# A change to a kernel

A Trainium2 kernel in Tile for eight cores. Each change is traced through the code before it is run; then its result is given, and at the end why.

## The inputs

From the reference program:

~~~python
kernel_name = 'mk_adaln_d1_jaxref_r8_2598e1'
~~~

The reference program's inputs, by name, type and shape, before any split over the cores:

~~~text
L0_attn_x: bfloat16 [16, 256, 256]
L0_attn_w0: bfloat16 [2, 128, 128]
L0_attn_w1: bfloat16 [2, 128, 128]
L0_attn_w2: bfloat16 [2, 128, 128]
L0_attn_W_qkv: bfloat16 [256, 768]
L0_attn_W_lr: bfloat16 [256, 6]
L0_attn_b_lr: bfloat16 [6]
L0_attn_W_proj: bfloat16 [256, 256]
L0_attn_onorm_w: bfloat16 [128]
L0_ffn_gate_w: bfloat16 [64, 256]
L0_ffn_w_gate: bfloat16 [64, 176, 256]
L0_ffn_w_up: bfloat16 [64, 176, 256]
L0_ffn_w_down: bfloat16 [64, 256, 176]
L0_ffn_sh_gate: bfloat16 [352, 256]
L0_ffn_sh_up: bfloat16 [352, 256]
L0_ffn_sh_down: bfloat16 [256, 352]
L0_c: bfloat16 [16, 256]
L0_wmod: bfloat16 [256, 1536]
~~~

## The kernel

This version passes the check below.

~~~python
import concourse.bass as bass
from concourse import mybir
F32 = mybir.dt.float32
BF = mybir.dt.bfloat16
ALU = mybir.AluOpType
ACT = mybir.ActivationFunctionType
AX = mybir.AxisListType
GROUPS = [list(range(8))]
NSA, NSB, NSC = 3.4375, -4.78125, 2.03125
LR0 = -4.600165843963623
KW, EW, DT, SW = 368, 992, 1984, 2240
MESH = ("core_a", "core_b", "hbm")
def dbg(name, ap):
    pass
def input_shard_spec():
    return {
        "L0_attn_x": (MESH, None, None),
        "L0_c": (MESH, None),
        "L0_ffn_w_gate": (MESH, None, None),
        "L0_ffn_w_up": (MESH, None, None),
        "L0_ffn_w_down": (MESH, None, None),
    }
def kernel(tc, ins, outs):
    nc = tc.nc
    V, S, G, T, Y = nc.vector, nc.scalar, nc.gpsimd, nc.tensor, nc.sync
    out = outs[0]
    pid = nc.vector.partition_id()
    from contextlib import ExitStack
    ctx = ExitStack()
    C = ctx.enter_context(tc.sbuf_pool(name="const", bufs=1))
    def ct(shape, dt, name):
        return C.tile(shape, dt, name=name, tag=name)
    xt = ct([128, 4, 256], BF, "xt")
    for b in range(2):
        Y.dma_start(out=xt[64 * b:64 * b + 64], in_=ins["L0_attn_x"][b].rearrange("(i c) d -> c i d", c=64))
    cT = ct([128, 2, 2], BF, "cT")
    for b in range(2):
        S.dma_start(out=cT[:, :, b], in_=ins["L0_c"][b].rearrange("(k p) -> p k", p=128), allow_slow_non_contiguous=True)
    EV = ctx.enter_context(tc.sbuf_pool(name="every", bufs=2))
    wmod = EV.tile([128, 2, 1536], BF, name="wmod", tag="ev", bufs=2)
    S.dma_start(out=wmod[:], in_=ins["L0_wmod"][:, :].rearrange("(k p) m -> p k m", p=128))
    actx = ExitStack()
    W = actx.enter_context(tc.sbuf_pool(name="stage", bufs=1))
    def at(shape, dt, name, bufs=1):
        return W.tile(shape, dt, name=name, tag=name, bufs=bufs)
    wqkv = at([128, 2, 768], BF, "wqkv")
    Y.dma_start(out=wqkv[:], in_=ins["L0_attn_W_qkv"][:, :].rearrange("(k p) m -> p k m", p=128))
    wlr = ct([128, 2, 6], BF, "wlr")
    S.dma_start(out=wlr[:], in_=ins["L0_attn_W_lr"][:, :].rearrange("(k p) m -> p k m", p=128))
    blr = ct([128, 6], BF, "blr")
    S.dma_start(out=blr[:], in_=ins["L0_attn_b_lr"][:].partition_broadcast(128))
    wn = {}
    for w in range(3):
        wn[w] = ct([128, 2, 128], BF, f"w{w}n")
        Y.dma_start(out=wn[w][:], in_=ins[f"L0_attn_w{w}"][:, :, :].rearrange("h p m -> p h m"))
    wp = ct([128, 2, 256], BF, "wp")
    S.dma_start(out=wp[:], in_=ins["L0_attn_W_proj"][:, :].rearrange("(h p) m -> p h m", p=128))
    onw = ct([128, 1], BF, "onw")
    S.dma_start(out=onw[:], in_=ins["L0_attn_onorm_w"][:].unsqueeze(1), allow_slow_non_contiguous=True)
    gwn = ct([64, 256], BF, "gwn")
    S.dma_start(out=gwn[:], in_=ins["L0_ffn_gate_w"][:, :])
    shn = W.tile([128, 2, 3, 256], BF, name="shn")
    for j, src in enumerate(("L0_ffn_sh_gate", "L0_ffn_sh_up")):
        S.dma_start(out=shn[:, j, 0:2], in_=ins[src][0:256, :].rearrange("(r p) d -> p r d", p=128))
        S.dma_start(out=shn[0:96, j, 2], in_=ins[src][256:352, :])
    shdn = W.tile([128, 2, 352], BF, name="shdn")
    S.dma_start(out=shdn[:], in_=ins["L0_ffn_sh_down"][:, :].rearrange("(h p) f -> p h f", p=128))
    idb = ct([128, 128], BF, "idb")
    G.memset(idb[:], 0.0)
    G.affine_select(out=idb[:], in_=idb[:], compare_op=ALU.not_equal, fill=1.0, base=0, pattern=[[-1, 128]], channel_multiplier=1)
    bdo = ct([128, 128], BF, "bdo")
    G.memset(bdo[:], 0.0)
    G.memset(bdo[0:64, 0:64], 1.0)
    G.memset(bdo[64:128, 64:128], 1.0)
    bdof = ct([128, 128], F32, "bdof")
    G.tensor_copy(out=bdof[:], in_=bdo[:])
    mLT = ct([128, 128], BF, "mLT")
    G.memset(mLT[:], 1.0)
    G.affine_select(out=mLT[:], in_=mLT[:], compare_op=ALU.is_gt, fill=0.0, base=0, pattern=[[1, 128]], channel_multiplier=-1)
    mBL = ct([128, 128], BF, "mBL")
    G.memset(mBL[:], 0.0)
    G.memset(mBL[0:64, 64:128], 1.0)
    mLE = ct([128, 128], BF, "mLE")
    G.tensor_tensor(out=mLE[:], in0=bdo[:], in1=mBL[:], op=ALU.add)
    ones = ct([128, 128], BF, "ones")
    G.memset(ones[:], 1.0)
    aI = ct([128, 512], BF, "aI")
    for j in range(4):
        G.tensor_scalar(out=aI[:, j * 128:j * 128 + 128], in0=idb[:], scalar1=NSA, scalar2=None, op0=ALU.mult)
    bI = ct([128, 128], BF, "bI")
    G.tensor_scalar(out=bI[:], in0=idb[:], scalar1=NSB, scalar2=None, op0=ALU.mult)
    half = ct([128, 64], F32, "half")
    G.memset(half[:], 0.5)
    mhalf = ct([128, 64], F32, "mhalf")
    G.memset(mhalf[:], -0.5)
    iota = ct([128, 32], F32, "iota")
    G.iota(out=iota[:], pattern=[[1, 32]], base=0, channel_multiplier=0, allow_small_or_imprecise_dtypes=True)
    mask4 = ct([128, 4], F32, "mask4")
    G.memset(mask4[:], 0.0)
    for j in range(4):
        G.memset(mask4[32 * j:32 * j + 32, j:j + 1], 1.0)
    ltab = ct([128, 8, 8], F32, "ltab")
    G.memset(ltab[:], 0.0)
    for r in range(8):
        if r:
            G.memset(ltab[:, r, 0:r], 1.0)
    modb = ct([128, 6, 256], F32, "modb")
    qkvT, qkn, LL, Kst = {}, {}, {}, {}
    lr = ct([128, 4, 2, 3], F32, "lr")
    x1 = ct([128, 4, 256], F32, "x1")
    h2 = ct([128, 4, 256], BF, "h2")
    h2T = ct([128, 2, 512], BF, "h2T")
    lg = ct([128, 4, 64], F32, "lg")
    sel = ct([128, 4, 64], BF, "sel")
    mx = ct([128, 4, 8], F32, "mx")
    K = actx.enter_context(tc.sbuf_pool(name="work", bufs=1))
    def wt(shape, dt, name, bufs=1):
        return K.tile(shape, dt, name=name, tag=name, bufs=bufs)
    pctx = ExitStack()
    PS = pctx.enter_context(tc.psum_pool(name="psA", bufs=1))
    def pG(name):
        return PS.tile([128, 3, 128], F32, name=name, tag="G", bufs=4)
    def pS(shape, dt, name):
        return PS.tile(shape, dt, name=name, tag="S", bufs=1)
    def pO_(shape, dt, name):
        return PS.tile(shape, dt, name=name, tag="O", bufs=1)
    def pC(shape, dt, name):
        return PS.tile(shape, dt, name=name, tag="C", bufs=2)
    def mm(o, l, r, start=True, stop=True):
        T.matmul(o, l, r, start=start, stop=stop, skip_group_check=True)
    cs = ct([128, 2, 2], F32, "cs")
    S.activation(out=cs[:], in_=cT[:], func=ACT.Sigmoid)
    cf = ct([128, 2, 2], F32, "cf")
    V.tensor_tensor(out=cf[:], in0=cs[:], in1=cT[:], op=ALU.mult)
    chl = [ct([128, 2, 2], BF, "chi"), ct([128, 2, 2], BF, "clo")]
    V.tensor_copy(out=chl[0][:], in_=cf[:])
    V.tensor_tensor(out=chl[1][:], in0=cf[:], in1=chl[0][:], op=ALU.subtract)
    csb = K.tile([128, 2, 2, 128], BF, name="csb", tag="sqq", bufs=1)
    for q in range(2):
        for b in range(2):
            V.tensor_copy(out=csb[:, q, :, 64 * b:64 * b + 64], in_=chl[q][:, :, b:b + 1].to_broadcast([128, 2, 64]))
    for j in range(3):
        pm = pS([128, 512], F32, "pm")
        for q in range(2):
            for k in range(2):
                mm(pm[:], csb[:, q, k, :], wmod[:, k, 512 * j:512 * j + 512], start=(q + k == 0), stop=(q + k == 2))
        S.copy(out=modb[:, 2 * j:2 * j + 2, :].rearrange("p a b -> p (a b)"), in_=pm[:])
    for j in (1, 4):
        V.tensor_scalar(out=modb[:, j], in0=modb[:, j], scalar1=1.0, scalar2=None, op0=ALU.add)
    sgn = K.tile([128, 256], F32, name="sgn", tag="t0", bufs=1)
    for j in (2, 5):
        V.tensor_scalar(out=sgn[:], in0=modb[:, j], scalar1=0.0, scalar2=2.0, op0=ALU.is_ge, op1=ALU.mult)
        V.scalar_tensor_tensor(out=modb[:, j], in0=modb[:, j], scalar=-1.0, in1=modb[:, j], op0=ALU.mult, op1=ALU.max)
        V.tensor_scalar(out=modb[:, j], in0=modb[:, j], scalar1=0.25, scalar2=None, op0=ALU.max)
        V.scalar_tensor_tensor(out=modb[:, j], in0=sgn[:], scalar=-1.0, in1=modb[:, j], op0=ALU.add, op1=ALU.mult)
    def layernorm(src, sh, sc, out_ap, tag, lo=None, E=None):
        st = wt([128, 6], F32, "st", 2)
        V.bn_stats(out=st[:], in_=src)
        mv = wt([128, 2], F32, "mv", 2)
        V.bn_aggr(out=mv[:], in_=st[:])
        ve = wt([128, 1], F32, "ve", 2)
        V.tensor_scalar(out=ve[:], in0=mv[:, 1:2], scalar1=1e-5, scalar2=None, op0=ALU.add)
        rs = wt([128, 1], F32, "rs", 2)
        G.tensor_tensor(out=rs[:], in0=ve[:], in1=mhalf[:, 0:1], op=ALU.pow)
        z = wt([128, 256], F32, "z", 2)
        V.tensor_scalar(out=z[:], in0=src, scalar1=mv[:, 0:1], scalar2=rs[:, 0:1], op0=ALU.subtract, op1=ALU.mult)
        if lo is None:
            V.tensor_tensor(out=z[:], in0=z[:], in1=modb[:, sc], op=ALU.mult)
            V.tensor_tensor(out=out_ap, in0=z[:], in1=modb[:, sh], op=ALU.add)
        else:
            E.tensor_tensor(out=z[:], in0=z[:], in1=modb[:, sc], op=ALU.mult)
            E.tensor_tensor(out=z[:], in0=z[:], in1=modb[:, sh], op=ALU.add)
            S.copy(out=out_ap, in_=z[:])
            E.tensor_tensor(out=lo, in0=z[:], in1=out_ap, op=ALU.subtract)
    R = wt([128, 2, 2, 3, 128], BF, "R", bufs=3)
    pw = pS([128, 2, 128], BF, "pw")
    for h in range(2):
        T.transpose(pw[:, h], wn[1][:, h, :], idb[:])
    for b in range(2):
        G.tensor_copy(out=R[:, :, b, 0], in_=wn[0][:])
        G.tensor_copy(out=R[:, :, b, 1], in_=wn[2][:])
        V.tensor_copy(out=R[:, :, b, 2], in_=pw[:])
    V.tensor_scalar(out=wp[:], in0=wp[:], scalar1=onw[:, 0:1], scalar2=None, op0=ALU.mult)
    wl2 = ct([128, 2, 2, 3], BF, "wl2")
    bl2 = ct([128, 2, 3], F32, "bl2")
    wv = wlr[:].rearrange("p k (i h) -> p k h i", h=2)
    bv = blr[:].rearrange("p (i h) -> p h i", h=2)
    for k in range(2):
        V.tensor_copy(out=wl2[:, k, :, 0:2], in_=wv[:, k, :, 0:3:2])
        V.tensor_copy(out=wl2[:, k, :, 2:3], in_=wv[:, k, :, 1:2])
    V.tensor_scalar(out=bl2[:, :, 0:2], in0=bv[:, :, 0:3:2], scalar1=LR0, scalar2=None, op0=ALU.add)
    V.tensor_scalar(out=bl2[:, :, 2:3], in0=bv[:, :, 1:2], scalar1=LR0, scalar2=None, op0=ALU.add)
    h1T = at([128, 2, 512], BF, "h1T")
    def stageA(ci):
        h1 = wt([128, 256], BF, "h1", 2)
        layernorm(xt[:, ci], 0, 1, h1[:], "l1")
        pt = pS([128, 2, 128], BF, "pt")
        for k in range(2):
            T.transpose(pt[:, k], h1[:, 128 * k:128 * k + 128], idb[:])
        S.copy(out=h1T[:, :, 128 * ci:128 * ci + 128], in_=pt[:])
        pl = pS([128, 6], F32, "pl")
        for k in range(2):
            mm(pl[:], h1T[:, k, 128 * ci:128 * ci + 128], wl2[:, k].rearrange("p h i -> p (h i)"), start=(k == 0), stop=(k == 1))
        V.tensor_tensor(out=lr[:, ci].rearrange("p h i -> p (h i)"), in0=pl[:], in1=bl2[:].rearrange("p h i -> p (h i)"), op=ALU.add)
    Kbuf = [at([128, 2, 3, 128], BF, f"Kst{q}") for q in range(2)]
    for q in range(2):
        G.memset(Kbuf[q][:], 0.0)
    def stageB(ci):
        qkvT[ci] = at([128, 6, 128], BF, "qkvT", 3)
        qkn[ci] = at([128, 6, 128], BF, "qkn", 2)
        LL[ci] = at([128, 2, 3, 128], BF, "LL", 2)
        Kst[ci] = Kbuf[ci % 2]
        pq = [pS([128, 4, 128], F32, "pq0"), pS([128, 2, 128], F32, "pq1")]
        sg = wt([128, 6, 128], F32, "sgq")
        for p, a, b in ((pq[0], 0, 4), (pq[1], 4, 6)):
            for k in range(2):
                mm(p[:].rearrange("p a b -> p (a b)"), h1T[:, k, 128 * ci:128 * ci + 128], wqkv[:, k, 128 * a:128 * b], start=(k == 0), stop=(k == 1))
            S.activation(out=sg[:, a:b], in_=p[:], func=ACT.Sigmoid)
        qk = qkn[ci]
        V.tensor_tensor(out=sg[:, 0:4], in0=pq[0][:], in1=sg[:, 0:4], op=ALU.mult)
        V.tensor_tensor(out=qk[:, 4:6], in0=pq[1][:], in1=sg[:, 4:6], op=ALU.mult)
        sq = wt([128, 4, 128], F32, "sqq")
        G.tensor_tensor(out=sq[:], in0=sg[:, 0:4], in1=sg[:, 0:4], op=ALU.mult)
        n = wt([128, 4], F32, "qn", 2)
        V.reduce_sum(out=n[:], in_=sq[:], axis=AX.X)
        G.tensor_tensor(out=n[:], in0=n[:], in1=half[:, 0:4], op=ALU.pow)
        V.tensor_scalar(out=n[:], in0=n[:], scalar1=1e-5, scalar2=None, op0=ALU.add)
        V.reciprocal(out=n[:], in_=n[:])
        V.tensor_tensor(out=qk[:, 0:4], in0=sg[:, 0:4], in1=n[:].unsqueeze(2).to_broadcast([128, 4, 128]), op=ALU.mult)
        pt = pS([128, 6, 128], BF, "pt6")
        for j in range(6):
            T.transpose(pt[:, j], qk[:, j], idb[:])
        S.copy(out=qkvT[ci][:], in_=pt[:])
        pg = pS([128, 4, 128], F32, "pgs")
        for j in range(4):
            mm(pg[:, j], qkvT[ci][:, 2 + j], qkvT[ci][:, 2 + j])
        for b in range(2):
            sl = slice(64 * b, 64 * b + 64)
            S.copy(out=Kst[ci][sl, :, 0:2, sl], in_=pg[sl, 0:2, sl].unsqueeze(2).to_broadcast([64, 2, 2, 64]))
            S.copy(out=Kst[ci][sl, :, 2, sl], in_=pg[sl, 2:4, sl])
    def stageB2(ci):
        for h in range(2):
            dg = wt([128, 3, 128], BF, "dg")
            G.tensor_tensor(out=dg[:], in0=idb[:].unsqueeze(1).to_broadcast([128, 3, 128]),
                            in1=lr[:, ci, h].unsqueeze(2).to_broadcast([128, 3, 128]), op=ALU.mult)
            pll = pS([128, 3, 128], F32, "pll")
            mm(pll[:].rearrange("p a b -> p (a b)"), bdo[:], dg[:].rearrange("p a b -> p (a b)"))
            for j in range(3):
                S.activation(out=LL[ci][:, h, j], in_=pll[:, j], func=ACT.Copy, scale=lr[:, ci, h, j:j + 1])
    stageA(0)
    stageB(0)
    for ci in range(1, 4):
        stageA(ci)
    lrf = lr[:].rearrange("p a b c -> p (a b c)")
    S.activation(out=lrf, in_=lrf, func=ACT.Softplus)
    stageB2(0)
    def norms(h, Rt, scl):
        sq = wt([128, 2, 3, 128], BF, "sqn", 2)
        V.tensor_tensor(out=sq[:], in0=Rt[:, h], in1=Rt[:, h], op=ALU.mult)
        pn = pC([128, 4], F32, "pn")
        for i in range(2):
            for b in range(2):
                mm(pn[:, 2 * i + b:2 * i + b + 1], sq[:, b, i, :], ones[:, 0:1])
        n6 = wt([128, 6], F32, "nn6", 2)
        V.reduce_sum(out=n6[:, 4:6], in_=sq[:, :, 2], axis=AX.X)
        if scl is None:
            V.tensor_copy(out=n6[:, 0:4], in_=pn[:])
        else:
            V.tensor_tensor(out=n6[:, 0:4], in0=pn[:], in1=scl, op=ALU.mult)
        return n6
    w0n = ct([128, 2, 6], F32, "w0n")
    for h in range(2):
        n6 = norms(h, R, None)
        G.tensor_tensor(out=w0n[:, h], in0=n6[:], in1=half[:, 0:6], op=ALU.pow)
    def flat(ap):
        return ap.rearrange("p a b -> p (a b)")
    def step(ci, R, sig):
        D = {}
        st = [dict(), dict()]
        for h in range(2):
            d = st[h]
            kT = qkvT[ci][:, 2 + h]
            vT = qkvT[ci][:, 4 + h]
            if sig is not None:
                vs = wt([128, 128], BF, f"vTs{h}")
                V.tensor_tensor(out=vs[:].rearrange("p (b c) -> p b c", b=2), in0=vT.rearrange("p (b c) -> p b c", b=2),
                                in1=sig[h]["s"][:, 4:6].unsqueeze(2).to_broadcast([128, 2, 64]), op=ALU.mult)
                vT = vs[:]
            pg = pG("pg")
            d["pg"] = pg
            for i in range(3):
                for b in range(2):
                    mm(pg[:, i, 64 * b:64 * b + 64], R[:, h, b, i], (vT if i == 2 else kT)[:, 64 * b:64 * b + 64])
        for h in range(2):
            d = st[h]
            pg = d["pg"]
            s = wt([128, 128], BF, f"s{h}")
            gh = wt([128, 2, 128], BF, f"gh{h}")
            if sig is None:
                S.activation(out=s[:], in_=pg[:, 0], func=ACT.Sigmoid)
                V.tensor_copy(out=gh[:], in_=pg[:, 0:2])
            else:
                for b in range(2):
                    S.activation(out=s[:, 64 * b:64 * b + 64], in_=pg[:, 0, 64 * b:64 * b + 64], func=ACT.Sigmoid, scale=sig[h]["s"][:, b:b + 1])
                V.tensor_tensor(out=gh[:].rearrange("p i (b c) -> p (i b) c", b=2), in0=pg[:, 0:2].rearrange("p i (b c) -> p (i b) c", b=2),
                                in1=sig[h]["s"][:, 0:4].unsqueeze(2).to_broadcast([128, 4, 64]), op=ALU.mult)
            dhh = wt([128, 128], BF, f"dhh{h}")
            V.tensor_tensor(out=dhh[:], in0=pg[:, 2], in1=gh[:, 1], op=ALU.mult)
            sgm = wt([128, 128], BF, f"sgm{h}")
            V.tensor_tensor(out=sgm[:], in0=gh[:, 0], in1=s[:], op=ALU.mult)
            T3 = wt([128, 3, 128], BF, f"T3{h}")
            V.tensor_tensor(out=T3[:, 1], in0=pg[:, 2], in1=sgm[:], op=ALU.mult)
            V.tensor_tensor(out=T3[:, 2], in0=sgm[:], in1=gh[:, 1], op=ALU.mult)
            u = wt([128, 128], BF, f"u{h}")
            V.scalar_tensor_tensor(out=u[:], in0=s[:], scalar=-1.0, in1=sgm[:], op0=ALU.add, op1=ALU.mult)
            V.tensor_tensor(out=u[:], in0=s[:], in1=u[:], op=ALU.subtract)
            V.tensor_tensor(out=T3[:, 0], in0=dhh[:], in1=u[:], op=ALU.mult)
            pGr = pG("pGr")
            for j in range(3):
                mm(pGr[:, j], T3[:, j], T3[:, j])
            Kd = wt([128, 3, 128], BF, f"Kd{h}")
            V.tensor_tensor(out=Kd[:], in0=pGr[:], in1=LL[ci][:, h], op=ALU.mult)
            d["T3"], d["Kd"] = T3, Kd
            pr = wt([128, 3, 128], BF, f"pr{h}")
            V.tensor_tensor(out=pr[:], in0=Kd[:], in1=Kst[ci][:, h], op=ALU.mult)
            ptr = pC([128, 8], F32, "ptr")
            for j in range(3):
                mm(ptr[:, j:j + 1], pr[:, j], ones[:, 0:1])
            tr = wt([128, 3], F32, f"tr{h}")
            V.tensor_copy(out=tr[:], in_=ptr[:, 0:3])
            mm(ptr[:, 4:7], bdof[:], tr[:])
            n3 = wt([128, 3], F32, f"n3{h}")
            V.tensor_scalar(out=n3[:], in0=ptr[:, 4:7], scalar1=0.0, scalar2=None, op0=ALU.max)
            G.tensor_tensor(out=n3[:], in0=n3[:], in1=half[:, 0:3], op=ALU.pow)
            V.tensor_scalar(out=n3[:], in0=n3[:], scalar1=1e-7, scalar2=None, op0=ALU.add)
            inv = wt([128, 3], F32, f"inv{h}")
            V.reciprocal(out=inv[:], in_=n3[:])
            i2 = wt([128, 3], F32, f"i2{h}")
            V.tensor_tensor(out=i2[:], in0=inv[:], in1=inv[:], op=ALU.mult)
            d["inv"], d["i2"] = inv, i2
            ku = [Kst[ci][:, h, 0], Kst[ci][:, h, 1], Kd[:, 2]]
            kv = [Kd[:, 0], Kd[:, 1], Kst[ci][:, h, 2]]
            pMT = pG("pMT")
            for j in range(3):
                mm(pMT[:, j], ku[j], kv[j])
            pM = pG("pM")
            for j in range(3):
                mm(pM[:, j], kv[j], ku[j])
            MT = wt([128, 3, 128], BF, f"MT{h}")
            cM = wt([128, 3, 128], BF, f"cM{h}")
            for j in range(3):
                S.activation(out=MT[:, j], in_=pMT[:, j], func=ACT.Copy, scale=i2[:, j:j + 1])
            V.scalar_tensor_tensor(out=cM[:], in0=pM[:], scalar=NSC, in1=i2[:].unsqueeze(2).to_broadcast([128, 3, 128]), op0=ALU.mult, op1=ALU.mult)
            d["MT"], d["cM"] = MT, cM
        for h in range(2):
            d = st[h]
            T3 = d["T3"]
            if sig is None:
                Ts = T3
            else:
                Ts = wt([128, 2, 128], BF, f"T3s{h}")
                G.tensor_tensor(out=Ts[:].rearrange("p i (b c) -> p (i b) c", b=2), in0=T3[:, 0:2].rearrange("p i (b c) -> p (i b) c", b=2),
                                in1=sig[h]["inv"][:, 0:4].unsqueeze(2).to_broadcast([128, 4, 64]), op=ALU.mult)
            pN = pC([128, 3, 128], BF, "pN")
            for j in range(3):
                T.transpose(pN[:, j], (T3 if j == 2 else Ts)[:, j], idb[:])
            dn = wt([128, 3, 128], BF, f"dn{h}")
            for j in range(3):
                S.activation(out=dn[:, j], in_=pN[:, j], func=ACT.Copy, scale=lr[:, ci, h, j:j + 1])
            d["dn"] = dn
        def cp(h, dst, src, sc=None):
            if sc is None:
                S.copy(out=dst, in_=src)
            else:
                S.activation(out=dst, in_=src, func=ACT.Copy, scale=sc)
        for h in range(2):
            d = st[h]
            pP = pG("pP")
            mm(flat(pP[:]), idb[:], aI[:, 0:384], start=True, stop=False)
            for j in range(3):
                mm(pP[:, j], d["MT"][:, j], bI[:], start=False, stop=False)
                mm(pP[:, j], d["MT"][:, j], d["cM"][:, j], start=False, stop=True)
            d["Pm"] = wt([128, 3, 128], BF, f"Pm{h}")
            cp(h, d["Pm"][:], pP[:])
        for h in range(2):
            d = st[h]
            pL = pG("pL")
            for j in range(3):
                mm(pL[:, j], d["Pm"][:, j], d["MT"][:, j])
            d["L1"] = K.tile([128, 3, 128], BF, name=f"L1{h}", tag=f"T3{h}", bufs=1)
            cp(h, d["L1"][:], pL[:])
        for h in range(2):
            d = st[h]
            pNT = pG("pNT")
            for j in range(3):
                mm(pNT[:, j], d["Pm"][:, j], d["L1"][:, j])
            d["NT"] = K.tile([128, 3, 128], BF, name=f"NT{h}", tag=f"Kd{h}", bufs=1)
            cp(h, d["NT"][:], pNT[:], NSC)
        def vfill(p, h, l):
            mm(flat(p[:, 0:2]), l, flat(st[h]["dn"][:, 0:2]), start=True, stop=False)
            mm(p[:, 2], l, qkn[ci][:, 4 + h], start=False, stop=False)
        def Vv(h, j):
            return st[h]["dn"][:, j] if j < 2 else qkn[ci][:, 4 + h]
        def Uu(h, j):
            return qkn[ci][:, 2 + h] if j < 2 else st[h]["dn"][:, 2]
        for h in range(2):
            d = st[h]
            pW = pG("pW")
            vfill(pW, h, bI[:])
            for j in range(3):
                mm(pW[:, j], d["NT"][:, j], Vv(h, j), start=False)
            d["W1"] = K.tile([128, 3, 128], BF, name=f"W1{h}", tag=f"cM{h}", bufs=1)
            cp(h, d["W1"][:], pW[:], 1.0 / NSC)
        for h in range(2):
            d = st[h]
            pTV = pG("pTV")
            vfill(pTV, h, aI[:, 0:128])
            for j in range(3):
                mm(pTV[:, j], d["NT"][:, j], d["W1"][:, j], start=False)
            d["TV"] = K.tile([128, 3, 128], BF, name=f"TV{h}", tag=f"MT{h}", bufs=1)
            cp(h, d["TV"][:], pTV[:])
        for h in range(2):
            d = st[h]
            pPU = pG("pPU")
            for j in range(3):
                mm(pPU[:, j], d["Pm"][:, j], Uu(h, j))
            d["PU"] = K.tile([128, 3, 128], BF, name=f"PU{h}", tag=f"pr{h}", bufs=1)
            V.tensor_tensor(out=d["PU"][:], in0=pPU[:], in1=d["inv"][:].unsqueeze(2).to_broadcast([128, 3, 128]), op=ALU.mult)
        Rn = wt([128, 2, 2, 3, 128], BF, "R", bufs=3)
        new = []
        for h in range(2):
            d = st[h]
            if sig is not None:
                R1s = wt([128, 2, 128], BF, f"R1s{h}")
                G.tensor_tensor(out=R1s[:], in0=R[:, h, :, 2], in1=sig[h]["s"][:, 4:6].unsqueeze(2).to_broadcast([128, 2, 128]), op=ALU.mult)
            for b in range(2):
                pX = pG("pX")
                mm(flat(pX[:, 0:2]), idb[:], flat(R[:, h, b, 0:2]), start=True, stop=False)
                mm(pX[:, 2], idb[:], R[:, h, b, 2] if sig is None else R1s[:, b], start=False, stop=False)
                sl = slice(64 * b, 64 * b + 64)
                for j in range(3):
                    l, r = (d["PU"], d["TV"]) if j < 2 else (d["TV"], d["PU"])
                    mm(pX[:, j], l[sl, j], r[sl, j], start=False)
                if b == 0:
                    S.copy(out=Rn[:, h, b], in_=pX[:])
                else:
                    V.tensor_copy(out=Rn[:, h, b], in_=pX[:])
        for h in range(2):
            n6 = norms(h, Rn, None if sig is None else sig[h]["sq"][:])
            G.tensor_tensor(out=n6[:], in0=n6[:], in1=half[:, 0:6], op=ALU.pow)
            V.tensor_scalar(out=n6[:], in0=n6[:], scalar1=1e-5, scalar2=None, op0=ALU.add)
            V.reciprocal(out=n6[:], in_=n6[:])
            sn = wt([128, 6], F32, f"sig{h}", bufs=3)
            V.tensor_tensor(out=sn[:], in0=n6[:], in1=w0n[:, h] if sig is None else sig[h]["w0s"][:], op=ALU.mult)
            nw = {"s": sn}
            if ci < 3:
                for nm, sh in (("inv", 4), ("sq", 4), ("w0s", 6)):
                    nw[nm] = wt([128, sh], F32, f"{nm}s{h}", bufs=2)
                V.reciprocal(out=nw["inv"][:], in_=sn[:, 0:4])
                G.tensor_tensor(out=nw["sq"][:], in0=sn[:, 0:4], in1=sn[:, 0:4], op=ALU.mult)
                G.tensor_tensor(out=nw["w0s"][:, 0:4], in0=w0n[:, h, 0:4], in1=sn[:, 0:4], op=ALU.mult)
                G.tensor_copy(out=nw["w0s"][:, 4:6], in_=w0n[:, h, 4:6])
            new.append(nw)
        return Rn, new
    posm = ct([128, 4, 64], F32, "posm")
    wq = ct([128, 4, 64], BF, "wq")
    def perm_out(ap):
        return ap.rearrange("t (p r i) -> t r p i", p=4, r=8)
    def nat_in(ap):
        return ap.rearrange("t (r p i) -> t r p i", r=8, p=4)
    def opath(ci, R, sig):
        E = V if ci == 3 else G
        s = wt([128, 2, 128], BF, "os")
        gh = wt([128, 2, 2, 128], BF, "ogh")
        sT = wt([128, 2, 128], BF, "osT")
        po = pO_([128, 2, 2, 128], F32, "po")
        for h in range(2):
            for i in range(2):
                for b in range(2):
                    mm(po[:, h, i, 64 * b:64 * b + 64], R[:, h, b, i], qkvT[ci][:, h, 64 * b:64 * b + 64])
        for h in range(2):
            V.tensor_tensor(out=gh[:, h].rearrange("p i (b c) -> p (i b) c", b=2), in0=po[:, h].rearrange("p i (b c) -> p (i b) c", b=2),
                            in1=sig[h]["s"][:, 0:4].unsqueeze(2).to_broadcast([128, 4, 64]), op=ALU.mult)
        S.activation(out=s[:], in_=gh[:, :, 0], func=ACT.Sigmoid)
        V.tensor_tensor(out=sT[:], in0=gh[:, :, 0], in1=gh[:, :, 1], op=ALU.mult)
        V.tensor_tensor(out=sT[:], in0=sT[:], in1=s[:], op=ALU.mult)
        pw = pO_([128, 2, 2, 128], BF, "pw1")
        for b in range(2):
            for h in range(2):
                T.transpose(pw[:, h, b], R[:, h, b, 2], idb[:])
        w1 = wt([128, 2, 2, 128], BF, "w1nat")
        S.copy(out=w1[:], in_=pw[:])
        po2 = pO_([128, 2, 128], F32, "po2")
        for h in range(2):
            for b in range(2):
                mm(po2[:, h, 64 * b:64 * b + 64], w1[:, h, b], sT[:, h, 64 * b:64 * b + 64])
        oT = wt([128, 2, 128], BF, "oT")
        for h in range(2):
            V.tensor_tensor(out=oT[:, h].rearrange("p (b c) -> p b c", b=2), in0=po2[:, h].rearrange("p (b c) -> p b c", b=2),
                            in1=sig[h]["s"][:, 4:6].unsqueeze(2).to_broadcast([128, 2, 64]), op=ALU.mult)
        osq = wt([128, 2, 128], BF, "osq")
        V.tensor_tensor(out=osq[:], in0=oT[:], in1=oT[:], op=ALU.mult)
        pms = pO_([128, 2], F32, "pms")
        for h in range(2):
            mm(pms[:, h:h + 1], osq[:, h], ones[:, 0:1])
        rs = wt([128, 2], F32, "ors", 2)
        V.tensor_scalar(out=rs[:], in0=pms[:], scalar1=1.0 / 128, scalar2=1e-5, op0=ALU.mult, op1=ALU.add)
        G.tensor_tensor(out=rs[:], in0=rs[:], in1=mhalf[:, 0:2], op=ALU.pow)
        pa = pO_([128, 2, 256], F32, "pa")
        for h in range(2):
            mm(pa[:, h], oT[:, h], wp[:, h, :])
        t0 = wt([128, 256], F32, "t0")
        S.activation(out=t0[:], in_=pa[:, 0], func=ACT.Copy, scale=rs[:, 0:1])
        V.scalar_tensor_tensor(out=t0[:], in0=pa[:, 1], scalar=rs[:, 1:2], in1=t0[:], op0=ALU.mult, op1=ALU.add)
        E.tensor_tensor(out=t0[:], in0=t0[:], in1=modb[:, 2], op=ALU.mult)
        E.tensor_tensor(out=x1[:, ci], in0=t0[:], in1=xt[:, ci], op=ALU.add)
        lo = wt([128, 256], BF, "h2lo")
        layernorm(x1[:, ci], 3, 4, h2[:, ci], "l2", lo=lo[:], E=E)
        pt = pO_([128, 4, 128], BF, "pt4")
        for k in range(2):
            T.transpose(pt[:, k], h2[:, ci, 128 * k:128 * k + 128], idb[:])
            T.transpose(pt[:, 2 + k], lo[:, 128 * k:128 * k + 128], idb[:])
        V.tensor_copy(out=h2T[:, :, 128 * ci:128 * ci + 128], in_=pt[:, 0:2])
        loT = wt([128, 2, 128], BF, "loT")
        S.copy(out=loT[:], in_=pt[:, 2:4])
        pl = pO_([128, 64], F32, "plg")
        for k in range(2):
            mm(pl[:], h2T[:, k, 128 * ci:128 * ci + 128], gwT[:, k, :], start=(k == 0), stop=False)
        for k in range(2):
            mm(pl[:], loT[:, k, :], gwT[:, k, :], start=False, stop=(k == 1))
        V.tensor_copy(out=lg[:, ci], in_=pl[:])
        V.max(out=mx[:, ci], in_=lg[:, ci])
        m6 = wt([128, 8], F32, "m6", 2)
        V.tensor_copy(out=m6[:, 0:6], in_=mx[:, ci, 0:6])
        V.tensor_copy(out=m6[:, 6:7], in_=mx[:, ci, 0:1])
        V.tensor_copy(out=m6[:, 7:8], in_=mx[:, ci, 0:1])
        rep = wt([128, 64], F32, "rep")
        V.match_replace(out=rep[:], in_to_replace=m6[:], in_values=lg[:, ci], imm_value=-3.0e38)
        V.tensor_tensor(out=sel[:, ci], in0=rep[:], in1=lg[:, ci], op=ALU.not_equal)
        pp = pO_([128, 64], F32, "pp")
        mm(pp[:], mLT[:], sel[:, ci])
        posf = wt([128, 64], F32, "posf")
        V.scalar_tensor_tensor(out=posf[:], in0=pp[:], scalar=1.0, in1=sel[:, ci], op0=ALU.add, op1=ALU.mult)
        V.tensor_scalar(out=perm_out(posm[:, ci]), in0=nat_in(posf[:]), scalar1=-1.0, scalar2=None, op0=ALU.add)
    gwT = ct([128, 2, 64], BF, "gwT")
    pgw = pS([128, 2, 64], BF, "pgw")
    for k in range(2):
        T.transpose(pgw[:, k], gwn[:, 128 * k:128 * k + 128], idb[0:64, 0:64])
    V.tensor_copy(out=gwT[:], in_=pgw[:])
    every = {}
    shT = ct([128, 2, 2, 352], BF, "shT")
    shdT = ct([128, 3, 256], BF, "shdT")
    wl = {}
    def load_pair(p):
        wgn = at([128, 2, 256], BF, "wgn", 2)
        wun = at([128, 2, 256], BF, "wun", 2)
        wgt = at([48, 2, 256], BF, "wgt", 2)
        wut = at([48, 2, 256], BF, "wut", 2)
        wdn = at([128, 2, 2, 176], BF, "wdn", 2)
        es = slice(2 * p, 2 * p + 2)
        for src, full, tail in (("L0_ffn_w_gate", wgn, wgt), ("L0_ffn_w_up", wun, wut)):
            Y.dma_start(out=full[:], in_=ins[src][es, 0:128, :].rearrange("e f d -> f e d"))
            Y.dma_start(out=tail[:], in_=ins[src][es, 128:176, :].rearrange("e f d -> f e d"))
        for h in range(2):
            Y.dma_start(out=wdn[:, h], in_=ins["L0_ffn_w_down"][es, 128 * h:128 * h + 128, :].rearrange("e p f -> p e f"))
        wl[p] = (wgn, wun, wgt, wut, wdn)
    def prep_pair(p, pp_):
        wgn, wun, wgt, wut, wdn = wl[p]
        stg = C.tile([128, SW], BF, name=f"stg{p}", tag="stg", bufs=4)
        G.memset(stg[:, DT:DT + 256], 0.0)
        for i in range(2):
            for k in range(2):
                G.memset(stg[:, EW * i + KW * k + 304:EW * i + KW * k + 320], 0.0)
        for i in range(2):
            e = i
            ea = stg[:, EW * i:EW * i + EW]
            pe = pp_([128, 960], BF, "pe")
            for k in range(2):
                ks = slice(128 * k, 128 * k + 128)
                b0 = 352 * k
                T.transpose(pe[:, b0:b0 + 128], wgn[:, e, ks], idb[:])
                T.transpose(pe[:, b0 + 128:b0 + 256], wun[:, e, ks], idb[:])
                t0, t1 = (wgt, wut) if i == 0 else (wut, wgt)
                T.transpose(pe[:, b0 + 256:b0 + 304], t0[:, e, ks], idb[0:48, 0:48])
                T.transpose(pe[:, b0 + 304:b0 + 352], t1[:, e, ks], idb[0:48, 0:48])
                T.transpose(pe[:, 704 + 128 * k:832 + 128 * k], wdn[:, k, e, 0:128], idb[:])
            cpy = V.tensor_copy if i == 0 else S.copy
            cpy(out=ea[:, 0:2 * KW].rearrange("p (k f) -> p k f", k=2)[:, :, 0:304], in_=pe[:, 0:704].rearrange("p (k f) -> p k f", k=2)[:, :, 0:304])
            cpy(out=ea[:, 0:2 * KW].rearrange("p (k f) -> p k f", k=2)[:, :, 320:368], in_=pe[:, 0:704].rearrange("p (k f) -> p k f", k=2)[:, :, 304:352])
            cpy(out=ea[:, 2 * KW:EW], in_=pe[:, 704:960])
            pdt = pp_([128, 256], BF, "pdt")
            for k in range(2):
                T.transpose(pdt[64 * i:64 * i + 48, 128 * k:128 * k + 128], wdn[:, k, e, 128:176], idb[:])
            V.tensor_copy(out=stg[64 * i:64 * i + 48, DT:DT + 256], in_=pdt[64 * i:64 * i + 48, :])
        stgs[p] = stg
    stgs = {}
    def bcast(p, pool, tag, bufs):
        every[p] = pool.tile([128, 8, SW], BF, name=f"every{p}", tag=tag, bufs=bufs)
        with tc.collective(replica_groups=GROUPS, shared_outs=[every[p][:]], sems=1) as cc:
            (recv,) = cc.sems
            inc = cc.remote_dma_broadcast_einops(every[p][:], stgs[p][:], remote_sem=recv, repeat="R p f -> S p R f")
            cc.wait_inc(recv, inc, acquire=[every[p][:]])
    def prep_shared():
        for j in range(2):
            pe = pO_([128, 704], BF, "psh")
            for k in range(2):
                for r in range(3):
                    n = 128 if r < 2 else 96
                    T.transpose(pe[:, 352 * k + 128 * r:352 * k + 128 * r + n], shn[0:n, j, r, 128 * k:128 * k + 128], idb[0:n, 0:n])
            V.tensor_copy(out=shT[:, j].rearrange("p a b -> p (a b)"), in_=pe[:])
        pe = pO_([128, 3, 256], BF, "pshd")
        for r in range(3):
            n = 128 if r < 2 else 96
            for k in range(2):
                T.transpose(pe[0:n, r, 128 * k:128 * k + 128], shdn[:, k, 128 * r:128 * r + n], idb[:])
        V.tensor_copy(out=shdT[:, 0:2], in_=pe[:, 0:2])
        V.tensor_copy(out=shdT[0:96, 2], in_=pe[0:96, 2])
    load_pair(0)
    load_pair(1)
    prep_pair(0, pO_)
    load_pair(2)
    bcast(0, EV, "ev", 2)
    states = []
    sig = None
    for ci in range(4):
        if ci < 3:
            with tc.high_priority(19800):
                stageB(ci + 1)
                stageB2(ci + 1)
        if ci > 0:
            with tc.high_priority(19920):
                opath(ci - 1, *states[ci - 1])
        with tc.high_priority(20000):
            R, sig = step(ci, R, sig)
        states.append((R, sig))
        if ci == 0:
            prep_pair(1, pO_)
            load_pair(3)
            prep_shared()
            bcast(1, EV, "ev", 2)
        if ci == 2:
            prep_pair(2, pS)
            prep_pair(3, pS)
    opath(3, *states[3])
    dbg("x1", x1[:])
    gp = pS([128, 4, 64], F32, "gp")
    for ci in range(4):
        for cj in range(4):
            mm(gp[:, ci], (mLT if cj == ci else mLE if cj < ci else mBL)[:], sel[:, cj], start=(cj == 0), stop=(cj == 3))
    pc = pO_([128, 64], F32, "pc")
    for ci in range(4):
        mm(pc[:], ones[:], sel[:, ci], start=(ci == 0), stop=(ci == 3))
    cnt = ct([128, 64], F32, "cnt")
    V.tensor_copy(out=cnt[:], in_=pc[:])
    gpos = K.tile([128, 4, 64], F32, name="gpos", tag="z", bufs=2)
    V.tensor_copy(out=gpos[:], in_=gp[:])
    call = ct([128, 8, 64], F32, "call")
    with tc.collective(replica_groups=GROUPS, shared_outs=[call[:]], sems=1) as cc:
        (recv,) = cc.sems
        inc = cc.remote_dma_broadcast_einops(call[:], cnt[:], remote_sem=recv, repeat="R p f -> S p R f")
        cc.wait_inc(recv, inc, acquire=[call[:]])
    nmx = ct([128, 4], F32, "nmx")
    V.tensor_scalar(out=nmx[:], in0=mx[:, :, 0], scalar1=-1.0, scalar2=None, op0=ALU.mult)
    Z = ct([128, 4], F32, "Z")
    ex = K.tile([128, 4, 64], F32, name="ex", tag="z", bufs=2)
    for ci in range(4):
        S.activation(out=ex[:, ci], in_=lg[:, ci], func=ACT.Exp, bias=nmx[:, ci:ci + 1], accum_out=Z[:, ci:ci + 1])
    V.tensor_tensor(out=ex[:], in0=ex[:], in1=sel[:], op=ALU.mult)
    sm = ct([128, 4], F32, "sm")
    V.reduce_sum(out=sm[:], in_=ex[:], axis=AX.X)
    V.scalar_tensor_tensor(out=sm[:], in0=Z[:], scalar=1e-20, in1=sm[:], op0=ALU.mult, op1=ALU.add)
    V.reciprocal(out=sm[:], in_=sm[:])
    t8 = K.tile([128, 8, 64], F32, name="t8", tag="sqq", bufs=1)
    lrow = ct([128, 8], F32, "lrow")
    V.tensor_copy(out=lrow[:], in_=ltab[:].rearrange("p a b -> p (a b)")[:, bass.ds(pid * 8, 8)])
    V.tensor_tensor(out=t8[:], in0=call[:], in1=lrow[:].unsqueeze(2).to_broadcast([128, 8, 64]), op=ALU.mult)
    base = ct([128, 64], F32, "base")
    V.reduce_sum(out=base[:], in_=t8[:].rearrange("p r e -> p e r"), axis=AX.X)
    V.tensor_tensor(out=gpos[:], in0=gpos[:], in1=base[:].unsqueeze(1).to_broadcast([128, 4, 64]), op=ALU.add)
    V.scalar_tensor_tensor(out=ex[:], in0=gpos[:], scalar=768.0, in1=ex[:], op0=ALU.is_lt, op1=ALU.mult)
    for ci in range(4):
        V.tensor_scalar(out=perm_out(wq[:, ci]), in0=nat_in(ex[:, ci]), scalar1=sm[:, ci:ci + 1], scalar2=None, op0=ALU.mult)
    dbg("lg", lg[:])
    dbg("wq", wq[:])
    pctx.close()
    actx.close()
    MP = ctx.enter_context(tc.sbuf_pool(name="moe", bufs=1, reuse_waits="tile"))
    def mt(shape, dt, name):
        return MP.tile(shape, dt, name=name, tag=name)
    def mw(shape, dt, name, bufs=2):
        return MP.tile(shape, dt, name=name, tag=name, bufs=bufs)
    bcast(2, MP, "ev2", 1)
    PM = ctx.enter_context(tc.psum_pool(name="psM", bufs=1, reuse_waits="tile"))
    y0 = PM.tile([128, 2, 256], F32, name="y0", tag="y0", bufs=1)
    y1 = PM.tile([128, 2, 256], F32, name="y1", tag="y1", bufs=1)
    yy = [y0, y1]
    def pB(shape, dt, name):
        return PM.tile(shape, dt, name=name, tag="B", bufs=6)
    hsT = mt([128, 3, 512], BF, "hsT")
    for r in range(3):
        n = 128 if r < 2 else 96
        pgm = pB([128, 512], F32, "pgm")
        pum = pB([128, 512], F32, "pum")
        for j, p in ((0, pgm), (1, pum)):
            for k in range(2):
                mm(p[0:n], shT[:, j, k, 128 * r:128 * r + n], h2T[:, k, :], start=(k == 0), stop=(k == 1))
        sl = mw([128, 512], BF, "shs")
        S.activation(out=sl[0:n], in_=pgm[0:n], func=ACT.Silu)
        V.tensor_tensor(out=hsT[0:n, r], in0=pum[0:n], in1=sl[0:n], op=ALU.mult)
    for ci in range(4):
        for r in range(3):
            n = 128 if r < 2 else 96
            mm(yy[ci // 2][:, ci % 2], hsT[0:n, r, 128 * ci:128 * ci + 128], shdT[0:n, r, :],
               start=(ci % 2 == 0 and r == 0), stop=False)
    hTt = [mt([128, 4, 128], BF, f"hTt{q}") for q in range(2)]
    for q in range(2):
        G.memset(hTt[q][:], 0.0)
    st = {}
    def moeA(gp_):
        Sg = mw([128, 4, 8, 32], BF, "Sg", 2)
        V.tensor_tensor(out=Sg[:], in0=posm[:, :, 8 * gp_:8 * gp_ + 8].unsqueeze(3).to_broadcast([128, 4, 8, 32]),
                        in1=iota[:].unsqueeze(1).unsqueeze(1).to_broadcast([128, 4, 8, 32]), op=ALU.is_equal)
        xg = mw([128, 2, 4, 256], BF, "xg", 2)
        for hf in range(2):
            for c2 in range(2):
                px = pB([128, 2, 256], F32, "px")
                for q in range(2):
                    ci = 2 * c2 + q
                    mm(px[:, q], h2[:, ci, 128 * hf:128 * hf + 128], Sg[:, ci].rearrange("t e s -> t (e s)"))
                (S.copy if hf == 0 else V.tensor_copy)(out=xg[:, hf, 2 * c2:2 * c2 + 2], in_=px[:])
        for g in (2 * gp_, 2 * gp_ + 1):
            st[g] = dict(xg=xg, Sg=Sg, o=128 * (g % 2))
    def moeT(g):
        d = st[g]
        o = 4 * (g % 2)
        Sw = mw([128, 4, 4, 32], BF, "Sw", 2)
        G.tensor_tensor(out=Sw[:], in0=d["Sg"][:, :, o:o + 4, :], in1=wq[:, :, 4 * g:4 * g + 4].unsqueeze(3).to_broadcast([128, 4, 4, 32]), op=ALU.mult)
        ST = mw([128, 4, 128], BF, "ST", 2)
        ps = pB([128, 4, 128], BF, "pst")
        for ci in range(4):
            T.transpose(ps[:, ci], Sw[:, ci].rearrange("t e s -> t (e s)"), idb[:])
        V.tensor_copy(out=ST[:], in_=ps[:])
        d["ST"] = ST
    def wcols(g, j):
        Rk, i = 2 * (g % 4) + j // 2, j % 2
        return every[g // 4][:, Rk, EW * i:EW * i + EW]
    def moeB(g):
        d = st[g]
        xv = d["xg"][:, :, :, d["o"]:d["o"] + 128].rearrange("p k c (e s) -> p k c e s", e=4)
        pg0 = pB([128, 4, 128], F32, "pg0")
        pu0 = pB([128, 4, 128], F32, "pu0")
        ptl = pB([128, 4, 128], F32, "ptl")
        for o, c0, m in ((pg0, 0, 128), (pu0, 128, 128), (ptl, 256, 112)):
            for j in range(4):
                for k in range(2):
                    mm(o[0:m, j].rearrange("p (c s) -> p c s", c=4), wcols(g, j)[:, KW * k + c0:KW * k + c0 + m], xv[:, k, :, j, :], start=(k == 0), stop=(k == 1))
        sg0 = mw([128, 4, 128], BF, "sg0")
        S.activation(out=sg0[:], in_=pg0[:], func=ACT.Silu)
        hT0 = mw([128, 4, 128], BF, "hT0")
        V.tensor_tensor(out=hT0[:], in0=pu0[:], in1=sg0[:], op=ALU.mult)
        sgt = mw([128, 4, 128], BF, "sgt")
        ht = hTt[g % 2]
        for i in range(2):
            a, b = (0, 64) if i == 0 else (64, 0)
            js = slice(i, 4, 2)
            S.activation(out=sgt[a:a + 48, js], in_=ptl[a:a + 48, js], func=ACT.Silu)
            V.tensor_tensor(out=ht[a:a + 48, js], in0=ptl[b:b + 48, js], in1=sgt[a:a + 48, js], op=ALU.mult)
        d["hT0"], d["ht"] = hT0, ht
    def moeC(g):
        d = st[g]
        Og = mw([128, 4, 256], BF, "Og", 2)
        for c2 in range(2):
            pO = pB([128, 2, 256], F32, "pO")
            for cc_ in range(2):
                ci = 2 * c2 + cc_
                for kk in range(2):
                    for j in range(4):
                        o = pO[32 * j:32 * j + 32, cc_]
                        if kk == 0:
                            mm(o, d["hT0"][:, j, 32 * ci:32 * ci + 32], wcols(g, j)[:, 2 * KW:EW], start=True, stop=False)
                        else:
                            mm(o, d["ht"][:, j, 32 * ci:32 * ci + 32], every[g // 4][:, 2 * (g % 4) + j // 2, DT:DT + 256], start=False, stop=True)
            (S.copy if c2 == 0 else V.tensor_copy)(out=Og[:, 2 * c2:2 * c2 + 2], in_=pO[:])
        for ci in range(4):
            mm(yy[ci // 2][:, ci % 2], d["ST"][:, ci, :], Og[:, ci, :], start=False, stop=(g == 15))
    moeA(0)
    for g in range(16):
        if g == 5:
            bcast(3, EV, "ev", 2)
        if g % 2 == 1 and g < 15:
            moeA((g + 1) // 2)
        moeB(g)
        moeT(g)
        if g > 0:
            moeC(g - 1)
    moeC(15)
    fin = mt([128, 4, 256], BF, "fin")
    tmp = mt([128, 4, 256], F32, "tmp")
    ov = out[:, :, :].rearrange("(r b) (i c) d -> b i c r d", b=2, c=64)
    fall2 = EV.tile([128, 2, 8, 512], BF, name="fall", tag="ev", bufs=2)
    for c2 in range(2):
        V.tensor_tensor(out=tmp[:, 2 * c2:2 * c2 + 2], in0=yy[c2][:], in1=modb[:, 5].unsqueeze(1).to_broadcast([128, 2, 256]), op=ALU.mult)
        V.tensor_tensor(out=fin[:, 2 * c2:2 * c2 + 2], in0=tmp[:, 2 * c2:2 * c2 + 2], in1=x1[:, 2 * c2:2 * c2 + 2], op=ALU.add)
        fall = fall2[:, c2]
        with tc.collective(replica_groups=GROUPS, shared_outs=[fall], sems=1) as cc:
            (recv,) = cc.sems
            inc = cc.remote_dma_broadcast_einops(fall, fin[:, 2 * c2:2 * c2 + 2].rearrange("p a b -> p (a b)"), remote_sem=recv, repeat="R p f -> S p R f")
            cc.wait_inc(recv, inc, acquire=[fall])
        for i in range(2):
            for b in range(2):
                e = Y if b == 0 else S
                e.dma_start(out=ov[b, 2 * c2 + i], in_=fall[64 * b:64 * b + 64, :, 256 * i:256 * i + 256])
    ctx.close()
~~~

## The check

Each version is built for the chip and then run in the instruction-level simulator with its race detector on. The run must end, and the outputs must be finite and agree with the reference within bounds. A version can fail by a data race, a semaphore race, a deadlock, NaN or inf, wrong values, a read of memory that it has not written, or a refusal by the build. The simulator fills memory that was never written with NaN and refuses most reads of bytes that still belong to an earlier tile. Tile gives a tile its slot at its first write; tiles of one tag take their slots in the order in which the code first writes them, while other ready work may be reordered; a deadlock over slots is found when the kernel is built.

## Change 1, to the kernel above

~~~diff
--- before.py
+++ after.py
@@ -254,9 +254,7 @@
     lrf = lr[:].rearrange("p a b c -> p (a b c)")
     S.activation(out=lrf, in_=lrf, func=ACT.Softplus)
     stageB2(0)
-    def norms(h, Rt, scl):
-        sq = wt([128, 2, 3, 128], BF, "sqn", 2)
-        V.tensor_tensor(out=sq[:], in0=Rt[:, h], in1=Rt[:, h], op=ALU.mult)
+    def norms(h, sq, scl):
         pn = pC([128, 4], F32, "pn")
         for i in range(2):
             for b in range(2):
@@ -270,7 +268,9 @@
         return n6
     w0n = ct([128, 2, 6], F32, "w0n")
     for h in range(2):
-        n6 = norms(h, R, None)
+        sq = wt([128, 2, 3, 128], BF, f"sqn{h}")
+        V.tensor_tensor(out=sq[:], in0=R[:, h], in1=R[:, h], op=ALU.mult)
+        n6 = norms(h, sq, None)
         G.tensor_tensor(out=w0n[:, h], in0=n6[:], in1=half[:, 0:6], op=ALU.pow)
     def flat(ap):
         return ap.rearrange("p a b -> p (a b)")
@@ -323,15 +323,11 @@
             d["T3"], d["Kd"] = T3, Kd
             pr = wt([128, 3, 128], BF, f"pr{h}")
             V.tensor_tensor(out=pr[:], in0=Kd[:], in1=Kst[ci][:, h], op=ALU.mult)
-            ptr = pC([128, 8], F32, "ptr")
-            for j in range(3):
-                mm(ptr[:, j:j + 1], pr[:, j], ones[:, 0:1])
-            tr = wt([128, 3], F32, f"tr{h}")
-            V.tensor_copy(out=tr[:], in_=ptr[:, 0:3])
-            mm(ptr[:, 4:7], bdof[:], tr[:])
+            ptr = pC([128, 3, 128], F32, "ptr")
+            mm(flat(ptr[:]), bdo[:], flat(pr[:]))
             n3 = wt([128, 3], F32, f"n3{h}")
-            V.tensor_scalar(out=n3[:], in0=ptr[:, 4:7], scalar1=0.0, scalar2=None, op0=ALU.max)
-            G.tensor_tensor(out=n3[:], in0=n3[:], in1=half[:, 0:3], op=ALU.pow)
+            V.reduce_sum(out=n3[:], in_=ptr[:], axis=AX.X)
+            G.tensor_scalar(out=n3[:], in0=n3[:], scalar1=0.0, scalar2=0.5, op0=ALU.max, op1=ALU.pow)
             V.tensor_scalar(out=n3[:], in0=n3[:], scalar1=1e-7, scalar2=None, op0=ALU.add)
             inv = wt([128, 3], F32, f"inv{h}")
             V.reciprocal(out=inv[:], in_=n3[:])
@@ -405,6 +401,13 @@
             return qkn[ci][:, 2 + h] if j < 2 else st[h]["dn"][:, 2]
         for h in range(2):
             d = st[h]
+            pPU = pG("pPU")
+            for j in range(3):
+                mm(pPU[:, j], d["Pm"][:, j], Uu(h, j))
+            d["PU"] = K.tile([128, 3, 128], BF, name=f"PU{h}", tag=f"pr{h}", bufs=1)
+            V.tensor_tensor(out=d["PU"][:], in0=pPU[:], in1=d["inv"][:].unsqueeze(2).to_broadcast([128, 3, 128]), op=ALU.mult)
+        for h in range(2):
+            d = st[h]
             pW = pG("pW")
             vfill(pW, h, bI[:])
             for j in range(3):
@@ -419,15 +422,9 @@
                 mm(pTV[:, j], d["NT"][:, j], d["W1"][:, j], start=False)
             d["TV"] = K.tile([128, 3, 128], BF, name=f"TV{h}", tag=f"MT{h}", bufs=1)
             cp(h, d["TV"][:], pTV[:])
-        for h in range(2):
-            d = st[h]
-            pPU = pG("pPU")
-            for j in range(3):
-                mm(pPU[:, j], d["Pm"][:, j], Uu(h, j))
-            d["PU"] = K.tile([128, 3, 128], BF, name=f"PU{h}", tag=f"pr{h}", bufs=1)
-            V.tensor_tensor(out=d["PU"][:], in0=pPU[:], in1=d["inv"][:].unsqueeze(2).to_broadcast([128, 3, 128]), op=ALU.mult)
         Rn = wt([128, 2, 2, 3, 128], BF, "R", bufs=3)
         new = []
+        sqs = {}
         for h in range(2):
             d = st[h]
             if sig is not None:
@@ -442,11 +439,11 @@
                     l, r = (d["PU"], d["TV"]) if j < 2 else (d["TV"], d["PU"])
                     mm(pX[:, j], l[sl, j], r[sl, j], start=False)
                 if b == 0:
-                    S.copy(out=Rn[:, h, b], in_=pX[:])
-                else:
-                    V.tensor_copy(out=Rn[:, h, b], in_=pX[:])
-        for h in range(2):
-            n6 = norms(h, Rn, None if sig is None else sig[h]["sq"][:])
+                    sqs[h] = wt([128, 2, 3, 128], BF, f"sqn{h}")
+                S.activation(out=sqs[h][:, b], in_=pX[:], func=ACT.Square)
+                V.tensor_copy(out=Rn[:, h, b], in_=pX[:])
+        for h in range(2):
+            n6 = norms(h, sqs[h], None if sig is None else sig[h]["sq"][:])
             G.tensor_tensor(out=n6[:], in0=n6[:], in1=half[:, 0:6], op=ALU.pow)
             V.tensor_scalar(out=n6[:], in0=n6[:], scalar1=1e-5, scalar2=None, op0=ALU.add)
             V.reciprocal(out=n6[:], in_=n6[:])
~~~

### Trace

1. The diff, hunk by hunk.
- `norms(h, sq, scl)` now takes the squares as an argument; its own `sqn` tile (tag `sqn`, 2 buffers) and multiply go.
- The `w0n` loop makes `sq` under tags `sqn0`/`sqn1`, one buffer each, and multiplies `R[:, h]` by itself.
- In `step`, `ptr` grows to `[128, 3, 128]` F32 in tag `C`. One matmul with `bdo` replaces three matmuls with `ones`, the `tr` copy and the `bdof` matmul. `n3` comes from `V.reduce_sum`, then a GpSimd `tensor_scalar` with max and pow.
- The `pPU`/`PU` loop moves from after `pTV` to before `pW` (PSUM tag `G`, SBUF tag `pr{h}`).
- `sqs[h]` is filled by a ScalarE `Square` of `pX`, and VectorE makes both `Rn` copies.

2. `norms`: does every name in it still resolve? It reads `sq[:, b, i, :]` and `sq[:, :, 2]`. In the first call `sq` is `[128, 2, 3, 128]` with `b` in dim 1, since `R[:, h]` has the shape `[b, 3, 128]`. That matches the old layout. In `step` the call passes `sqs[h]` of the same shape, and `sqs = {}` is set before the loop. Both calls have three arguments, so the names close.

3. Space of the new tags. Old: one tag of 2 × 1536 bytes per partition. New: two tags of 1 × 1536 bytes. The sum is equal, and the `tr0`/`tr1` tags vanish. SBUF does not grow.

4. Slots of `sqn{h}`. Writes to `sqn0` come in the order: the `w0n` loop, then steps 0, 1, 2, 3. Each next write needs the previous tile's readers finished: four `pn` matmuls and one `reduce_sum`, all in the previous `norms(0, ...)`. Do those readers need anything made by the next step? They need a `C` slot for `pn` and an `n6` buffer (`nn6`, 2). Neither depends on the new `sqn0` tile, so no cycle forms. The same holds for `sqn1`.

5. Is `sqs[h]` wholly written before it is read? At `b = 0` the tile is created and `sqs[h][:, 0]` is written with 3 × 128 columns. At `b = 1`, `sqs[h][:, 1]` is written and no new tile is made, because the `wt` call sits under `if b == 0`. The readers are in the following `for h` loop, so both halves are covered. The `S.activation` and `V.tensor_copy` stand outside the `if`, so `Rn[:, h, 0]` and `Rn[:, h, 1]` are both written.

6. `ptr` shape and bank. 3 × 128 × 4 = 1536 bytes fits one 2048-byte bank, and `flat` gives 384 columns, under 512. Tag `C` already holds one bank per slot, so the eight banks (G 4, S 1, O 1, C 2) stand. `flat` is defined ahead of `step`. Both operands `bdo` and `pr` are BF tiles; the default `start=True, stop=True` clears the bits of the bank, and no second group is open in it.

7. Does the new sum equal the old one? Old: column n received the sum over all rows k of `pr[k, j, n]`, and `bdof` then summed the columns n inside row m's 64-block. New: `bdo` sums the rows k inside m's block for each column, and `reduce_sum` sums all 128 columns. One is a sum over the block's columns and all rows, the other over the block's rows and all columns. They agree if `pr` is zero off the two diagonal blocks. `pr` is `Kd * Kst[ci][:, h]`. `Kbuf` is cleared by `G.memset(Kbuf[q][:], 0.0)`, and `stageB` writes only `Kst[ci][sl, :, 0:2, sl]` and `Kst[ci][sl, :, 2, sl]`, with the same `sl` for rows and columns. Off-block entries stay 0 for all four chunks, including when `ci % 2` reuses a buffer. `Kd` is finite, so the products are 0 and the sums are equal up to fp32 order.

8. The new GpSimd instruction: `G.tensor_scalar(out=n3[:], in0=n3[:], scalar1=0.0, scalar2=0.5, op0=ALU.max, op1=ALU.pow)`. `n3` is an SBUF F32 tile written by `V.reduce_sum`, so no PSUM operand reaches GpSimd. The PSUM read is on VectorE, with one tensor input and an F32 output. Is pow legal here? GpSimd already runs `ALU.pow` in `tensor_tensor` and `tensor_scalar` with an immediate, and VectorE uses two-op forms. The Trainium skill does not say whether this combination is accepted; nothing printed speaks against it, and a small doubt remains. A negative rounded sum is raised to 0 before the power, and `1e-7` is added before `V.reciprocal`, so no NaN or inf arises.

9. The moved `PU` loop. Its inputs are `d["Pm"]` (written after `pP`), `Uu(h, j)` from `qkn` and `dn` (both written earlier), and `d["inv"]`. `Uu` is defined just above. `PU{h}` takes the slot of `pr{h}`, whose only reader is now the single `ptr` matmul, long past. The next `pr{h}`, in the next step, waits for the `pX` matmuls that read `PU`; those precede it.

10. PSUM tag `G`, four slots, now in the order pP, pP, pL, pL, pNT, pNT, pPU, pPU, pW, pW, pTV, pTV, then four `pX`. The first `pPU` needs the first `pL` freed, by its copy into `L1`; the second needs the second. `pW` waits for the `pNT` copies, `pTV` for a slot that an earlier tile frees, and the `pX` tiles for the `pW` and `pTV` copies. Each release depends on earlier tiles only. The chain has no back edge.

11. Two readers of `pX`. `S.activation(out=sqs[h][:, b], in_=pX[:], func=ACT.Square)` and `V.tensor_copy(out=Rn[:, h, b], in_=pX[:])` read one bank from two engines with no data dependence. By the Trainium skill's PSUM page, even two reads in the same bank and quadrant collide. Is anything ordering them? Tile's bank-level tracking serializes two engines on one bank of a tensor, so the pair is ordered and the slot is freed after both. The suspicion closes on that tracker.

12. `Square` legality: it is in the skill's list of activation functions, output BF to SBUF, input F32 PSUM. The function's table load is placed by the compiler. Its result differs from the old one only by squaring the unrounded value instead of the BF `Rn`, a relative change near BF rounding per element that averages out in sums of 128.

13. The scale factors. `norms` still multiplies `pn` by `sig[h]["sq"]` for the first four columns, and columns 4:6 use the raw third matrix, as `R1s` already folds its scale into `pX`. The squares represent the same `Rn`, so the `sig` update is unchanged. `bdof` keeps its writer and loses its reader, which does no harm.

14. Forecast. No certain fault was met. The riskiest new access is the double read of `pX`, closed by Tile's same-bank ordering; the sum swap is closed by the zeroed off-diagonal blocks of `Kbuf`. What remains is the acceptance of the max-pow `tensor_scalar` on GpSimd and small rounding shifts ahead of the top-6 choice. A pass is expected.

Verdict before the run: it passes the check (chance of passing: 86 in 100).

### Result

The version was refused by the build.

~~~text
AssertionError: tensor_scalar on nc.gpsimd: op0=max and op1=pow must each be one of bypass, add, subtract, mult, max, min, is_equal, is_gt, is_ge, is_le, is_lt, the Pool engine's TENSOR_SCALAR op set (neuron-cc: NCC_IXCG966 "Instruction engine check failed (Pool)"; a bit-vector op pair is a Vector-engine-only form there, NCC_IBIR766). not_equal and the bit-vector ops run on nc.vector.tensor_scalar; divide, pow, mod and abs_max on neither engine's tensor_scalar
~~~

## Trying a fix

The build refuses one instruction. The message names op0=max and op1=pow of a `tensor_scalar` on `nc.gpsimd`; max is in its list of Pool ops and pow is not. Change 1 set it off by folding the clamp and the root of `n3` into `G.tensor_scalar(..., scalar1=0.0, scalar2=0.5, op0=ALU.max, op1=ALU.pow)`. Step 8 doubted this form but let it stand, on a claim that GpSimd already ran pow in `tensor_scalar`. The passing kernel's GpSimd pow calls are all `tensor_tensor` against `half` or `mhalf`; its GpSimd `tensor_scalar` calls, for `aI` and `bI`, only multiply. By the message pow runs on neither engine's `tensor_scalar`, so moving the line to VectorE would not help. The repair needs a clamp and a separate power: `V.tensor_scalar` with max, then `G.tensor_tensor` with `half[:, 0:3]`. No other printed `tensor_scalar` uses pow.

~~~diff
--- before.py
+++ after.py
@@ -328,5 +328,6 @@
             n3 = wt([128, 3], F32, f"n3{h}")
             V.reduce_sum(out=n3[:], in_=ptr[:], axis=AX.X)
-            G.tensor_scalar(out=n3[:], in0=n3[:], scalar1=0.0, scalar2=0.5, op0=ALU.max, op1=ALU.pow)
+            V.tensor_scalar(out=n3[:], in0=n3[:], scalar1=0.0, scalar2=None, op0=ALU.max)
+            G.tensor_tensor(out=n3[:], in0=n3[:], in1=half[:, 0:3], op=ALU.pow)
             V.tensor_scalar(out=n3[:], in0=n3[:], scalar1=1e-7, scalar2=None, op0=ALU.add)
             inv = wt([128, 3], F32, f"inv{h}")
~~~

Both replacement forms stood in the passing kernel. `n3` is still clamped before the root, stays F32 `[128, 3]` in SBUF, and no tile or byte is added. The one instruction becomes two, ordered through `n3`. What the refusal may have hidden is the rest of the change, among it the moved `PU` loop, the `bdo` sum, the `Square` of `pX`, and the rounding of the new squares before the top-6 choice. A pass is likely. Chance of passing: 88 in 100.

The patched version passed the check.

The run confirms that the clamp and the power, as two instructions, are accepted, and that the rest of change 1 passes with them; the patched version was not run on a chip. The patch cures the fault for the check. It gives up only the fusion of the clamp with the power, and the clamp runs on VectorE again, as in the passing kernel. The moved `PU` loop, the `bdo` sum and the `Square` passed together, and no run tested any of them alone.

## Why change 1 failed

The rule comes from the build's own message: each op of a `tensor_scalar` on `nc.gpsimd` has to be in the op set of that instruction on that engine, whatever the engine accepts in another instruction. The lines before the change kept to it, because the exponent was a tensor, `half`, filled by `G.memset(half[:], 0.5)`. Turning that exponent into an immediate is what moved the power into the other instruction.

On a chip. The build refuses this version, so no program exists and nothing reaches a chip.

The trace in hindsight. Step 8 went wrong. It quoted the right instruction and asked whether pow is legal there, then answered that GpSimd "already runs `ALU.pow` in `tensor_tensor` and `tensor_scalar` with an immediate". Read as a claim of pow in both instructions, its second half is false; read only as saying that GpSimd runs a `tensor_scalar` with an immediate, it is true but does not support pow there. The step also leaned on VectorE's two-op forms, which say nothing about the Pool engine's op set.

A search for `ALU.pow` in the kernel before the change would have shown that no `tensor_scalar` carries it, and that two constant tiles, `half` and `mhalf`, supply the exponents 0.5 and -0.5 as tensors. That does not print the rule, but it marks the fused form as new and unproven. Step 14 kept the doubt yet called the double read of `pX` the riskiest access. The patched version passes with that double read in place.

To carry over. When a change fuses elementwise operations or moves an ALU op between `tensor_tensor` and `tensor_scalar`, check each op against the op set of that instruction on that engine, and treat a pairing that no earlier line uses as unproven.
